# A change to a kernel

A Trainium2 kernel in raw Bass. Each change is traced through the code before it is run; then its result is given, and at the end why.

## The inputs

From the reference program:

~~~python
kernel_name = 'mk_prb_d2_jaxref_r4_0341c4'
~~~

The reference program's inputs, by name, type and shape:

~~~text
L0_attn_hidden_states: float32 [1, 4096, 256]
L0_attn_c_attn_w: float32 [256, 768]
L0_attn_c_attn_b: float32 [768]
L0_attn_c_proj_w: float32 [256, 256]
L0_attn_c_proj_b: float32 [256]
L0_ffn_kernel: bfloat16 [256, 256]
L0_ffn_input_scale: float32 [1]
L0_ffn_kernel_scale: float32 [1]
L0_ffn_bias: bfloat16 [256]
L1_attn_Wqkv: float32 [256, 768]
L1_attn_Wproj: float32 [256, 256]
L1_ffn_n1_w: float32 [256]
L1_ffn_n2_w: float32 [256]
L1_ffn_wq: float32 [256, 256]
L1_ffn_wk: float32 [256, 256]
L1_ffn_wv: float32 [256, 256]
L1_ffn_wo: float32 [256, 256]
L1_ffn_qn_w: float32 [16]
L1_ffn_kn_w: float32 [16]
L1_ffn_gate_w: float32 [4, 256]
L1_ffn_e0_up: float32 [512, 256]
L1_ffn_e0_down: float32 [256, 512]
L1_ffn_e1_w1: float32 [512, 256]
L1_ffn_e1_w2: float32 [512, 256]
L1_ffn_e1_down: float32 [256, 512]
L1_ffn_e2_l1: float32 [512, 256]
L1_ffn_e2_l2: float32 [512, 512]
L1_ffn_e2_l3: float32 [512, 512]
L1_ffn_e2_l4: float32 [256, 512]
L1_ffn_e3_down: float32 [256, 256]
L1_ffn_e3_up: float32 [512, 256]
L1_ffn_e3_out: float32 [256, 512]
~~~

## The kernel

This version passes the check below. Parts that the changes do not touch are left out, as marked.

~~~python
from contextlib import ExitStack
import numpy as np
import concourse.bass as bass
from concourse import mybir
F32 = mybir.dt.float32
BF16 = mybir.dt.bfloat16
F16 = mybir.dt.float16
U32 = mybir.dt.uint32
F32R = mybir.dt.float32r
ALU = mybir.AluOpType
ACT = mybir.ActivationFunctionType
AX = mybir.AxisListType
P = 128
TOKENS, DIM = 4096, 256
HEADS, HEAD_DIM = 16, 16
STRIP = 512
STRIPS = TOKENS // STRIP
BLOCKS = STRIP // P
DC = DIM // P
GROUP = 4
GROUPS = HEADS // GROUP
GCOL = 32
TERMS = ((0, 0), (0, 1), (1, 0))
TROWS = len(TERMS) * HEAD_DIM
MROWS = 2
SROWS = TROWS + MROWS
HALF = P // 2
PAIRS = GROUP // 2
SCALE = HEAD_DIM ** -0.5
STRIDE = 8
NSTR = TOKENS // STRIDE
NEG0 = -10000.0 / SCALE
NEG1 = -1e30
LN_EPS = 1e-5
RMS_EPS = 1.1920929e-07
MASKED = 64
KEPT = DIM - MASKED
# ... lines 38 to 43 stand in the diff
    def __init__(self, engine, sem):
        self.engine, self.sem, self.n = engine, sem, 0
    def then(self, instruction):
        instruction.then_inc(self.sem, 1)
        self.n += 1
    def settle(self):
        self.engine.wait_ge(self.sem, self.n)
def rows_of(dram, strip):
# ... lines 52 to 55 left out
def products(pe, out_ap, left, right, chunks):
    pairs = [(l, r, c) for c in range(chunks) for l, r in ((0, 0), (0, 1), (1, 0))]
    for n, (l, r, c) in enumerate(pairs):
        m = pe.matmul(out_ap, left(l, c), right(r, c), start=(n == 0), stop=(n == len(pairs) - 1))
    return m
def _build(nc, ctx, d, out):
    pe, dve, act, pool, sp = nc.tensor, nc.vector, nc.scalar, nc.gpsimd, nc.sync
    def sem(name):
        return ctx.enter_context(nc.semaphore(name))
    def sbuf(stack, name, shape, dt=F32):
        return stack.enter_context(nc.sbuf_tensor(name, shape, dt))
# ... lines 67 to 71 left out
    parts_d = [[scratch(f"parts_scratch{a}_{s}", (QK, TOKENS)) for s in range(2)] for a in range(3)]
# ... lines 73 to 75 left out
    psum = ctx.enter_context(nc.psum_tensor("psum", [P, 8, 512], F32))
# ... lines 77 to 79 left out
    chain, pool_chain = Chain(dve, sem("dve_chain")), Chain(pool, sem("pool_chain"))
# ... lines 81 to 87 left out
    def stage_end(finals):
        for engine in (pe, dve, act, pool, sp):
            for last_sem, value in finals:
                engine.wait_ge(last_sem, value)
# ... lines 92 to 99 left out
    with ExitStack() as st1:
# ... lines 101 to 115 left out
        stage = [sbuf(st1, f"stage1_{i}", [P, 3 * DIM]) for i in range(DC)]
# ... lines 117 to 144 left out
        def embed_sp():
# ... lines 146 to 157 left out
            for c in range(DC):
                sp.dma_start(stage[c][:], w_view[:, c, :]).then_inc(stage_in[c], 16)
# ... lines 160 to 228 left out
        def embed_act():
# ... lines 230 to 232 left out
            def high(s):
# ... lines 234 to 237 left out
                act.activation(xt[s % 2][0][:], pair(3 * s), ACT.Copy).then_inc(xt_high_set, 1)
            def square(n, width):
# ... lines 240 to 242 left out
                act.activation(q8_c[:, :, 0:width], q8_a[:, :, 0:width], ACT.Square).then_inc(squared, 1)
            def square_nans(n, width):
                act.wait_ge(marked, n + 1)
                act.activation(q8_c[:, :, 0:width], q8_c[:, :, 0:width], ACT.Square).then_inc(nan_squared, 1)
# ... lines 247 to 251 left out
            for s in range(STRIPS):
                for b in range(BLOCKS):
# ... lines 254 to 257 left out
                    act.activation(qkns[s % 2][:, b, :], psum[:, 4 + i % 2, :], ACT.Copy).then_inc(qk_copied, 1)
# ... lines 259 to 274 left out
                for half in range(2):
# ... lines 276 to 278 left out
                    act.activation(ys[half][:].rearrange("p b n -> p (b n)"), psum[:, 6 + half, :], ACT.Copy,
                                   scale=product8[:, 0:1]).then_inc(y_copied, 1)
        def embed_dve():
            ve, sd, rs, t = (small[:, i, :] for i in range(4))
            def norm(s):
# ... lines 284 to 291 left out
                dve.tensor_scalar(ve, mv[:, :, 1], LN_EPS, None, ALU.add).then_inc(var_ready, 1)
# ... lines 293 to 318 left out
            def find_nans(n, width):
                c = q8_c[:, :, 0:width]
                dve.wait_ge(squared, n + 1)
                dve.tensor_scalar(c, c, FP8_FIRST_NAN ** 2, 3e38, ALU.is_ge, ALU.mult).then_inc(marked, 1)
            def write(n, width, out_tile):
                dve.wait_ge(rounded, n + 1)
                dve.wait_ge(nan_squared, n + 1)
                dve.scalar_tensor_tensor(out=out_tile, in0=q8_c[:, :, 0:width], scalar=0.0, in1=q8_a[:, :, 0:width],
                                         op0=ALU.mult, op1=ALU.add).then_inc(quantised, 1)
# ... lines 328 to 336 left out
            for c in range(DC):
# ... lines 338 to 340 left out
                dve.tensor_tensor(wqkv[1][:, c, :], stage[c][:], wqkv[0][:, c, :].bitcast(F32), ALU.subtract).then_inc(wqkv_split, 1)
# ... lines 342 to 350 left out
            for s in range(STRIPS):
                vt = ves[s % 2]
                for half in range(2):
# ... lines 354 to 356 left out
                    for i in range(2):
                        b = 2 * half + i
                        dve.tensor_tensor(
                            vt[:, b, :].rearrange("p (h n) -> p h n", n=GCOL)[:, :, 0:HEAD_DIM],
                            psum[:, 6 + half, i * DIM:(i + 1) * DIM].rearrange("p (h n) -> p h n", n=HEAD_DIM),
                            bqkv[:, QK:QK + DIM].rearrange("p (h n) -> p h n", n=HEAD_DIM), ALU.add).then_inc(v_biased, 1)
# ... lines 363 to 380 left out
                for half in range(2):
# ... lines 382 to 387 left out
                    dve.tensor_tensor(x_half, x_half, y[:], ALU.add).then_inc(summed, 1)
                if s + 1 < STRIPS:
                    quantise(s + 1)
        def embed_pool():
# ... lines 392 to 394 left out
            def base(s):
                pool.wait_ge(normed, s + 1)
                x = xs[s % 3]
                for b in range(BLOCKS):
                    m = pool.tensor_tensor(x[:, b, :], x[:, b, :], bproj[:], ALU.add)
# ... lines 400 to 406 left out
        embed_pe()
        embed_act()
        embed_dve()
        embed_pool()
        stage_end([(gemm8_done, 2 * STRIPS), (y_copied, 2 * STRIPS), (summed, 2 * STRIPS), (part_low_set, 2 * STRIPS), (ones_stored, 16),
                   (v_stored[0], 64 * 4), (v_stored[1], 64 * 4), (parts_stored, 32 * STRIPS),
                   (base_stored[0], 16 * 3), (base_stored[1], 16 * 3), (base_stored[2], 16 * 2)])
    queries_in, ao_stored = [sem(f"queries_in{i}") for i in range(8)], [sem(f"aos_stored{i}") for i in range(2)]
# ... lines 415 to 432 stand in the diff
            if n >= len(units) - STRIPS:
                return sizes[n] + 4
            return min(max(sizes) + 4, 10 + int((2 * BLOCKS * (ends[n] - sizes[n])) ** 0.5))
        order = []
        ahead = [(n, t) for n in range(len(units)) for t in tiles_of(n)]
        at = 0
        def emit_tiles(goal):
            nonlocal at
            while at < min(goal, len(ahead)):
                n, tile = ahead[at]
                first_tile = at == 0 or ahead[at - 1][0] != n
                if first_tile:
                    order.append(("queries", n + 1, None))
                order.append(("tile", n, tile))
                of_unit = at - 4 * (ends[n] - sizes[n])
                if of_unit == 5 and n >= 1:
                    order.append(("hand", n - 1, None))
                at += 1
                if at == 4 * ends[n]:
                    order.append(("negate", n, None))
                    if n == len(units) - 1:
                        order.append(("hand", n, None))
        for n in range(len(units)):
            emit_tiles(4 * (ends[n] - sizes[n] + lead(n)))
            emit_tiles(4 * ends[n] + 6)
            order.append(("unit", n, None))
            for c in range(sizes[n]):
                m = ends[n] - sizes[n] + c
                emit_tiles(4 * (m + lead(n)) + 2)
                for h in range(GROUP):
                    order.append(("score", n, (m, c, h)))
                    if n >= 1 and c == 1 and h == 3:
                        order.append(("out", n - 1, None))
                    if h % 2 == 1:
                        emit_tiles(4 * (m + lead(n)) + (2, 4)[h // 2])
                if c >= 1:
# ... lines 469 to 478 stand in the diff
            masks_in, bias_set = sem(f"masks_{stage}_in"), sem(f"after_bias_{stage}_set")
            side_filled, side_freed = sem(f"side_filled_{stage}"), sem(f"side_freed_{stage}")
# ... lines 481 to 490 stand in the diff
            neg_rows = [sbuf(st, f"neg_rows_{stage}_{i}", [MROWS * GROUP * BLOCKS, P], F32R) for i in range(2)]
            outs = [sbuf(st, f"outs_{stage}_{i}", [P, STRIP]) for i in range(2)]
            recips = [sbuf(st, f"recips_{stage}_{i}", [P, BLOCKS, GROUP]) for i in range(2)]
            aos = [sbuf(st, f"aos_{stage}_{i}", [P, BLOCKS, GROUP * HEAD_DIM]) for i in range(2)]
# ... lines 495 to 500 stand in the diff
                halves = [(eye2, "c_ident_bf"), (tri_key2, "c_tri_key")]
            if sparse:
                after_add = sbuf(st, "after_add", [P, 2 * NSTR - P // STRIDE], F16)
                str_keys = [sbuf(st, f"str_keys_{i}", [P, PAIRS, NSTR], F32R) for i in range(2)]
                str_values = [sbuf(st, f"str_values_{i}", [P, NSTR // P, GROUP * GCOL]) for i in range(2)]
                mask_q = sbuf(st, "mask_q", [P, P // STRIDE], F16)
                eye2 = sbuf(st, "eye2_h", [P, 2, P], F16)
                mask_k2 = sbuf(st, "mask_k2", [P, 2, 2 * P * STRIDE - STRIP], F16)
                after_bias = sbuf(st, "after_bias", [P, 1])
                tri0_q2 = sbuf(st, "tri0_q2", [P, 2, P], F16)
                tri0_k2 = sbuf(st, "tri0_k2", [P, 2, P], F16)
# ... lines 512 to 514 left out
            def load_keys(queue, group, tokens, loaded):
                a, g = groups[group]
                for odd in range(2):
                    for i, (_, part) in enumerate(TERMS):
                        src = parts_d[a][part][DIM + g * GROUP * HEAD_DIM:DIM + (g + 1) * GROUP * HEAD_DIM, tokens]
                        first_row = odd * HALF + i * HEAD_DIM
                        queue.dma_start(keys[group % 2][first_row:first_row + HEAD_DIM, :, tokens].bitcast(F32),
                                        src.rearrange("(h o e) t -> o e h t", o=2, e=HEAD_DIM)[odd]).then_inc(loaded, 16)
            def load_values(queue, group):
                a, g = groups[group]
                queue.dma_start(values[group % 2][:], v_d[a][g].rearrange("(b p) n -> p b n", p=P)).then_inc(values_in[group % 2], 16)
                if sparse:
                    queue.dma_start(str_values[group % 2][:], v_d[a][g].rearrange("(c p e) n -> p c e n", p=P, e=STRIDE)
                                    [:, :, STRIDE - 1, :]).then_inc(str_in[group % 2], 16)
            def attend_sp():
                def load_queries(n):
                    a, g, j = units[n]
                    if n >= held:
                        sp.wait_ge(weighed, ends[n - held])
                    for odd in range(2):
                        for i, (part, _) in enumerate(TERMS):
                            src = parts_d[a][part][g * GROUP * HEAD_DIM:(g + 1) * GROUP * HEAD_DIM, j * STRIP:(j + 1) * STRIP]
                            first_row = odd * HALF + i * HEAD_DIM
                            sp.dma_start(queries[n % held][first_row:first_row + HEAD_DIM, :, :].bitcast(F32),
                                         src.rearrange("(h o e) t -> o e h t", o=2, e=HEAD_DIM)[odd]).then_inc(queries_in[n % 8], 16)
                def load_split(i):
                    tiles, loaded, chunks = splits
                    src, high, _ = chunks[i]
                    if i >= 2:
                        sp.wait_ge(split_done, i - 1)
                    sp.dma_start(tiles[i % 2][:, 0:high.shape[1]], src).then_inc(loaded[i % 2], 16)
                for tile, name in masks:
                    sp.dma_start(tile[:], d[name]).then_inc(masks_in, 16)
                for tile, name in halves:
                    for odd in range(2):
                        sp.dma_start(tile[odd * HALF:(odd + 1) * HALF, :, :], d[name][:, 0:tile.shape[2]].rearrange("(a r) n -> r a n", r=HALF)).then_inc(masks_in, 16)
                for tile in keys:
                    for odd in range(2):
                        first_row = odd * HALF + TROWS
                        sp.dma_start(tile[first_row:first_row + MROWS, :, :].bitcast(F32), ones_d).then_inc(masks_in, 16)
                if sparse:
                    load_keys(sp, 0, slice(0, TOKENS), first_keys_in)
                    load_queries(0)
                else:
                    load_keys(sp, 0, slice(0, STRIP), first_keys_in)
                    load_queries(0)
                for kind, n, what in order:
                    if kind == "queries" and n < len(units):
                        load_queries(n)
# ... lines 564 to 577 stand in the diff
                group = n // STRIPS
                if group == 0:
                    pe.wait_ge(first_keys_in, 96)
                    if not sparse and n >= 1:
                        pe.wait_ge(keys_in[0], 96)
                else:
                    pe.wait_ge(keys_in[group % 2], 96 * (group // 2 + (1 if group % 2 or not sparse else 0)))
            def attend_pe():
                def rows(h, n):
                    return slice(h % 2 * HALF, h % 2 * HALF + n)
                def add_masks(banks, mask, start, stop):
                    for part in range(2):
                        for odd, bank in banks:
                            own = slice(odd * HALF, (odd + 1) * HALF)
                            addend = mask[own, part, :]
                            if bank.shape[1] > addend.shape[1]:
                                addend = addend.unsqueeze(1).broadcast_to([HALF, BLOCKS, P])
                            m = pe.matmul(bank, eye2[own, part, :], addend, start=start and part == 0, stop=stop and part == 1)
                    return m
                pe.wait_ge(masks_in, 16 * mask_loads)
                for kind, n, what in order:
                    if kind not in ("tile", "hand", "out", "unit", "score", "weigh"):
                        continue
                    a, g, j = units[n]
                    k, q = keys[n // STRIPS % 2], queries[n % held]
                    v = values[n // STRIPS % 2]
                    if kind in ("tile", "hand", "out"):
# ... lines 605 to 611 stand in the diff
                            pe.wait_ge(queries_in[n % 8], 128 * ((past + n) // 8) + 96)
                            wait_keys(n)
                            if sparse:
                                pe.wait_ge(compacted, 2 * (n // STRIPS + 1))
                        if kc == "strided":
                            m = pe.matmul(bank, q[rows(h, TROWS), h // 2, b * P:(b + 1) * P], str_keys[n // STRIPS % 2][rows(h, TROWS), h // 2, :],
                                          start=True, stop=True)
                        elif kc == "local":
                            add_masks([(h, bank)], tri0_q2, True, False)
                            for i in range(PAIRS):
                                for block in (b, b + 1):
# ... lines 623 to 628 stand in the diff
                                          k[rows(h, TROWS), h // 2, kc * STRIP:kc * STRIP + width], start=True, stop=True)
                        m.then_inc(side_filled, 1)
                    elif kind == "hand":
                        pe.wait_ge(negated, past + n + 1)
                        pe.transpose(bank[0:MROWS * GROUP * BLOCKS, 0:P], neg_parts[n % 2][:].bitcast(F32).rearrange("p o s h b -> p (o s h b)"),
                                     ident[:]).then_inc(side_filled, 1)
                    elif kind == "out":
                        pe.wait_ge(pv_copied, past + n + 1)
                        for b in range(BLOCKS):
                            m = pe.transpose(bank[:, b * P:(b + 1) * P], outs[n % 2][:, b * P:(b + 1) * P], ident[:])
                        m.then_inc(side_filled, 1)
                    elif kind == "unit":
                        pe.wait_ge(queries_in[n % 8], 128 * ((past + n) // 8 + 1))
                    elif kind == "score":
                        m_at, c, h = what
                        i = 2 * m_at + h // 2
                        at2 = 2 * (i % 2)
                        if h % 2 == 0 and i >= 2:
                            pe.wait_ge(exp_done, i - 1)
                        if h % 2 == 0:
                            continue
                        pair = [psum[:, at2, :], psum[:, at2 + 1, :]]
                        if not sparse:
                            diagonal = c >= BLOCKS * j
                            first_col = max(0, c - BLOCKS * j) * P
                            for odd in range(2):
                                own, full = rows(odd, SROWS), pair[odd]
                                m = pe.matmul(full[:, first_col:STRIP], k[own, h // 2, c * P:(c + 1) * P], q[own, h // 2, first_col:STRIP],
# ... lines 657 to 659 left out
                        elif c < NSTR // P:
                            before = j * STRIP - c * P * STRIDE
                            partly = -STRIP < before < P * STRIDE
                            for odd in range(2):
                                own, full = rows(odd, SROWS), pair[odd]
                                m = pe.matmul(full, str_keys[n // STRIPS % 2][own, h // 2, c * P:(c + 1) * P], q[own, h // 2, :],
                                              start=True, stop=not partly)
                            if partly:
                                m = add_masks(list(enumerate(pair)), mask_k2[:, :, before:before + STRIP], False, True)
                        else:
                            add_masks(list(enumerate(pair)), tri0_k2, True, False)
                            for b in range(BLOCKS):
                                at = j * STRIP + b * P
                                for odd, full in enumerate(pair):
                                    own = rows(odd, SROWS)
                                    m = pe.matmul(full[:, b * P:(b + 1) * P], k[own, h // 2, at:at + P], q[own, h // 2, b * P:(b + 1) * P],
                                                  start=False, stop=(b == BLOCKS - 1))
                        m.then_inc(scored, 1)
                    else:
                        m_at, c = what
                        if c == 0:
                            pe.wait_ge(values_in[n // STRIPS % 2], 16 * (n // STRIPS // 2 + 1))
                            if sparse:
                                pe.wait_ge(str_in[n // STRIPS % 2], 16 * (n // STRIPS // 2 + 1))
                            if n >= 1:
                                pe.wait_ge(pv_copied, past + n)
                        pe.wait_ge(exp_done, 2 * m_at + 2)
                        local = sparse and c == NSTR // P
                        for b in (range(BLOCKS) if local else (None,)):
                            for h in range(GROUP):
                                own_rows = slice(h * GCOL, (h + 1) * GCOL)
                                if local:
                                    cols, vt = slice(b * P, (b + 1) * P), v[:, BLOCKS * j + b, own_rows]
                                elif sparse:
# ... lines 694 to 700 stand in the diff
            def attend_act():
                def compact(group):
                    if group == 0:
                        act.wait_ge(first_keys_in, 96)
                        act.wait_ge(masks_in, 16 * mask_loads)
                    else:
                        act.wait_ge(keys_in[group % 2], 96 * (group // 2 + group % 2))
                    if group >= 2:
                        act.wait_ge(weighed, ends[STRIPS * (group - 1) - 1])
                    for odd in range(2):
                        own = slice(odd * HALF, odd * HALF + SROWS)
                        act.activation(str_keys[group % 2][own, :, :], keys[group % 2][own, :, STRIDE - 1::STRIDE].bitcast(F32),
                                       ACT.Copy).then_inc(compacted, 1)
# ... lines 714 to 739 stand in the diff
                    chain.then(dve.memset(after_add[:, 0:NSTR - P // STRIDE], 0.0))
                    chain.then(dve.memset(after_add[:, NSTR:], NEG0))
                    dve.wait_ge(masks_in, 16 * mask_loads)
                    chain.then(dve.tensor_copy(after_add[:, NSTR - P // STRIDE:NSTR], mask_q[:]))
                else:
                    chain.then(dve.memset(causal_add[:], 0.0))
                    chain.settle()
                    chain.then(dve.tensor_copy(causal_add[:, STRIP - P:STRIP], tri_query[:]))
                chain.settle()
                for kind, n, what in order:
                    if kind == "tile":
                        kc, h, b = what
# ... lines 752 to 757 stand in the diff
                            if kc == "strided":
                                first = (STRIPS * BLOCKS - 1 - BLOCKS * j - b) * P // STRIDE
                                mask = after_add[:, first:first + NSTR]
# ... lines 761 to 787 stand in the diff
                        dve.tensor_tensor(low, negs, high.bitcast(F32), ALU.subtract).then_inc(negated, 1)
                    elif kind == "hand":
                        e = side_at[kind, n, what]
                        dve.wait_ge(side_filled, e + 1)
                        if n >= 2:
                            dve.wait_ge(queries_in[(n - 2) % 8], 128 * ((past + n - 2) // 8 + 1))
                        dve.tensor_copy(neg_rows[n % 2][:], psum[0:MROWS * GROUP * BLOCKS, 5 + e % 3, 0:P]).then_inc(side_freed, 1)
                    elif kind == "out":
                        e = side_at[kind, n, what]
                        bank, r = psum[:, 5 + e % 3, :], recips[n % 2]
                        dve.wait_ge(side_filled, e + 1)
                        turned = bank.rearrange("p (b h n) -> p b h n", b=BLOCKS, n=GCOL)
                        chain.then(dve.reciprocal(r[:], turned[:, :, :, HEAD_DIM]))
                        chain.settle()
                        if n >= 2:
                            dve.wait_ge(ao_stored[n % 2], 16 * ((past + n) // 2))
                        dve.tensor_tensor(aos[n % 2][:].rearrange("p b (h n) -> p b h n", h=GROUP), turned[:, :, :, 0:HEAD_DIM],
                                          r[:].unsqueeze(3).broadcast_to([P, BLOCKS, GROUP, HEAD_DIM]), ALU.mult).then_inc(side_freed, 1)
            def attend_pool():
                tiles, loaded, chunks = splits
                def load(group):
                    if group == 1:
                        pool.wait_ge(weighed, ends[0])
                    else:
# ... lines 812 to 835 stand in the diff
    stage3 = [sbuf(middle_early, f"stage3_{i}", [P, 3 * DIM]) for i in range(2)]
    attend((0,), "sparse", (stage3, [sem(f"stage3_in{i}") for i in range(2)], [
        chunk for name, src, n_out in (("wproj0", d["L0_attn_c_proj_w"], DIM), ("w_rotary", d["L1_attn_Wqkv"], 3 * DIM),
                                       ("w_moe_qkv", d["moe_qkv"], 3 * DIM))
        for chunk in matrix(middle_early, name, src, DIM, n_out)]), 0)
    with middle_early, ExitStack() as st3:
        weights_in = sem("middle_weights_in")
        base_in, ao_in = ([sem(f"{k}{i}") for i in range(2)] for k in ("base_in", "ao0_in"))
# ... lines 844 to 948 left out
        def middle_pe():
            def wait_pair(kind, n, half):
                at = pair_at[kind, n, half]
                if at >= 2:
                    user, k, which = pair_users[at - 2]
# ... lines 954 to 1045 left out
        def middle_act():
# ... lines 1047 to 1051 left out
            def high_attention(s):
# ... lines 1053 to 1055 left out
                act.activation(aot[0][:], pair("ao", s, 0), ACT.Copy).then_inc(ao_high_set, 1)
            def high_x(s):
                for half in range(2):
# ... lines 1059 to 1061 left out
                    act.activation(xts[half][0][:], pair("x", s, half), ACT.Copy).then_inc(x_high_set, 1)
            def copy_v(s, a, half):
# ... lines 1064 to 1066 left out
                for i in range(2):
                    act.activation(ves[a - 1][:, 2 * half + i, :].rearrange("p (h n) -> p h n", n=GCOL)[:, :, 0:HEAD_DIM],
                                   psum[:, 6 + half, i * DIM:(i + 1) * DIM].rearrange("p (h n) -> p h n", n=HEAD_DIM),
                                   ACT.Copy).then_inc(v_copied, 1)
            def make_parts(s, a):
# ... lines 1072 to 1074 left out
                for half in range(2):
                    act.wait_ge(parts_turned, 2 * k + half + 1)
                    act.activation(parts[k % 2][0][:, 2 * half:2 * half + 2, :], pair("parts", k, half), ACT.Copy).then_inc(part_high_set, 1)
# ... lines 1078 to 1082 left out
            for s in range(STRIPS):
# ... lines 1084 to 1090 left out
                for b in range(BLOCKS):
# ... lines 1092 to 1094 left out
                    act.activation(qkns[u % 3][:, b, :], psum[:, 4 + b % 2, :], ACT.Copy).then_inc(head_copied, 1)
# ... lines 1096 to 1109 left out
        def middle_dve():
            def norm_scale(kind, s, which, var, eps):
                ve, sd, rs, t = (which[:, i, :] for i in range(4))
                dve.tensor_scalar(ve, var, eps, None, ALU.add).then_inc(var_ready, 1)
# ... lines 1114 to 1122 left out
            def residual(s):
                x, xn = xs[s % 2], xns[s % 2]
                dve.wait_ge(base_in[s % 2], 16 * (s // 2 + 1))
                for half in range(2):
                    dve.wait_ge(x1_done, 2 * s + half + 1)
                    x_half = x[:, 2 * half:2 * half + 2, :]
                    dve.tensor_tensor(x_half, x_half, psum[:, 6 + half, :].rearrange("p (b n) -> p b n", b=2), ALU.add).then_inc(x1_summed, 1)
# ... lines 1130 to 1163 left out
            def rotate(s):
                for b in range(BLOCKS):
# ... lines 1166 to 1170 left out
                    bank, t, r = psum[:, 4 + b % 2, :], sines[n % 2], rots[n % 2]
# ... lines 1172 to 1174 left out
                    for two in range(2):
                        dve.tensor_tensor(t4[:, :, :, two], q4[:, :, :, 1 - two],
                                          s4[:, :, two].unsqueeze(1).broadcast_to([P, 2 * HEADS, HEAD_DIM // 2]), ALU.mult).then_inc(turned_set, 1)
                    dve.tensor_tensor(r[:].rearrange("p (h n) -> p h n", n=HEAD_DIM), bank.rearrange("p (h n) -> p h n", n=HEAD_DIM),
                                      cos[:, blk, :].unsqueeze(1).broadcast_to([P, 2 * HEADS, HEAD_DIM]), ALU.mult).then_inc(rotated, 1)
            def sum_heads(s, b):
                n = BLOCKS * s + b
                dve.wait_ge(head_squared, n + 1)
                dve.tensor_reduce(hms[s % 2][:, b, :], squares[n % 2][:].rearrange("p (h n) -> p h n", n=HEAD_DIM), AX.X, ALU.add).then_inc(head_summed, 1)
            def scale_heads(s):
# ... lines 1185 to 1190 left out
                dve.tensor_tensor(q3, q3, rs.unsqueeze(2).broadcast_to([P, BLOCKS * 2 * HEADS, HEAD_DIM]), ALU.mult).then_inc(scaled, 1)
# ... lines 1192 to 1229 left out
        def middle_pool():
# ... lines 1231 to 1240 left out
            for s in range(STRIPS):
                for b in range(BLOCKS):
# ... lines 1243 to 1246 left out
                    pool.tensor_tensor(qkns[2 * s % 3][:, b, :], rots[n % 2][:], sines[n % 2][:], ALU.add).then_inc(rot_added, 1)
                for b in range(BLOCKS):
# ... lines 1249 to 1252 left out
                    pool.tensor_tensor(squares[n % 2][:], qkns[(2 * s + 1) % 3][:, b, :], qkns[(2 * s + 1) % 3][:, b, :], ALU.mult).then_inc(head_squared, 1)
# ... lines 1254 to 1280 left out
    with ExitStack() as st5:
# ... lines 1282 to 1308 left out
        for name, n_in, n_out, first_col in (
                ("e0_down", HID, DIM, MASKED), ("e2_l2", HID, HID, 0), ("e1_down", HID, DIM, MASKED), ("e3_down", DIM, DIM, 0),
                ("e2_l3", HID, HID, 0), ("e3_up", DIM, HID, 0), ("e2_l4", HID, DIM, MASKED), ("e3_out", HID, DIM, MASKED)):
# ... lines 1312 to 1318 left out
        for name, _, _, n_out, _, gate in layers:
# ... lines 1320 to 1365 left out
        def experts_pe():
# ... lines 1367 to 1403 left out
            def hidden(s, layer):
                name, source, n_in, n_out, _, gate = layers[layer]
# ... lines 1406 to 1457 left out
        def experts_act():
            def combine(s):
# ... lines 1460 to 1462 left out
                act.activation(a2t[:], turn_bank, ACT.Copy).then_inc(features_set, 1)
# ... lines 1464 to 1466 left out
                act.activation(a1t[:], turn_bank, ACT.Copy).then_inc(features_set, 1)
                act.wait_ge(var_ready, s + 1)
                act.activation(small[:, 1, :], small[:, 0, :], ACT.Sqrt).then_inc(rooted, 1)
            def high_norm(s):
# ... lines 1471 to 1474 left out
                act.activation(xft[0][:], turn_bank, ACT.Copy).then_inc(features_set, 1)
            def router(s):
                act.wait_ge(logit_ready, s + 1)
                act.activation(prob[:], logit[:], ACT.Exp).then_inc(prob_ready, 1)
            def hidden(s, layer):
                name, _, _, n_out, func, gate = layers[layer]
# ... lines 1481 to 1500 left out
        def experts_dve():
# ... lines 1502 to 1504 left out
            def combine(s):
                xa = xas[s % 2]
                dve.wait_ge(xa_in[s % 2], 16 * (s // 2 + 1))
                for half in range(2):
# ... lines 1509 to 1511 left out
                    dve.tensor_tensor(kept, kept, o_bank(k)[:, 0:2 * KEPT].rearrange("p (b n) -> p b n", b=2), ALU.add).then_inc(o_freed, 1)
# ... lines 1513 to 1517 left out
                dve.tensor_scalar(ve, ms[:], RMS_EPS, None, ALU.add).then_inc(var_ready, 1)
# ... lines 1519 to 1532 left out
                for half in range(2):
# ... lines 1534 to 1536 left out
                    dve.tensor_tensor(x_half, x_half, o_bank(k).rearrange("p (b n) -> p b n", b=2), ALU.add).then_inc(o_freed, 1)
# ... lines 1538 to 1540 left out
                dve.tensor_tensor(xa[:], xa[:], x1[:], ALU.add).then_inc(summed, 1)
# ... lines 1542 to 1544 left out
            def router(s):
# ... lines 1546 to 1563 left out
                own = prob[:].unsqueeze(3).broadcast_to([P, BLOCKS, EXPERTS, EXPERTS])
# ... lines 1565 to 1587 left out
            def hidden(s, layer):
                name, _, _, n_out, _, gate = layers[layer]
# ... lines 1590 to 1604 left out
                for f in range(n_out):
# ... lines 1606 to 1608 left out
                    if gate:
                        u = per_h * s + first_h[layer] + 2 * f + 1
                        dve.wait_ge(h_done, u + 1)
                        dve.tensor_tensor(g[:], g[:], h_bank(u), ALU.mult).then_inc(gated, 1)
# ... lines 1613 to 1616 left out
            def expert_out(s, e):
                xa = xas[s % 2]
                for b in range(BLOCKS):
# ... lines 1620 to 1626 left out
                    dve.scalar_tensor_tensor(out=kept, in0=o_bank(k)[:, 0:KEPT], scalar=wts[s % 2][:, b, e:e + 1],
                                             in1=kept, op0=ALU.mult, op1=ALU.add).then_inc(o_freed, 1)
# ... lines 1629 to 1670 left out
def shape_constants(bf16):
    part = np.arange(P)[:, None]
    col = np.arange(P)[None, :]
    key_after = (part > col)
    own = np.arange(P // STRIDE)[None, :]
# ... lines 1676 to 1718 left out
~~~

## The check

Each version is built for the chip and then run in the instruction-level simulator with its race detector on. The run must end, and the outputs must be finite and agree with the reference within bounds. A version can fail by a data race, a semaphore race, a deadlock, NaN or inf, wrong values, a read of memory that it has not written, or a refusal by the build. The simulator fills memory that was never written with NaN and refuses most reads of bytes that still belong to an earlier tile. The race detector takes semaphore waits and drains, with what follows from them, as order. Queue order serves between TensorE's matmuls and transposes, except in the row-tile case below; on another engine it does not order a compute instruction's write after an earlier compute instruction's read, whatever the distance. It also counts as data races, when nothing orders them, two engines on one PSUM bank and 32-partition quadrant, reads included; two matmuls from different row tiles of one tiling mode into one bank and quadrant; and two Pool instructions in which different Q7 cores both read or both write the same 16 partitions, the cores being counted from each operand's start partition. A wait on an engine's compute instruction covers its earlier compute instructions. Most reads of SBUF or PSUM bytes last written under another tensor's name are refused, padding included.

## Change 1, to the kernel above

~~~diff
--- before.py
+++ after.py
@@ -38,6 +38,7 @@
 QK = 2 * DIM
 FP8_FIRST_NAN = 480.0
 EXPERTS = 4
+MERGE_FROM = 4
 HID = 512
 HC = HID // P
 class Chain:
@@ -415,18 +416,40 @@
     pv_copied, negated = sem("pv_copied"), sem("negated")
     def attend(jobs, stage, splits, past):
         sparse = jobs == (0,)
-        held = 4 if sparse else 8
+        held = 4 if sparse else 7
         groups = [(a, g) for a in jobs for g in range(GROUPS)]
         units = [(a, g, j if n % 2 == 0 else STRIPS - 1 - j) for n, (a, g) in enumerate(groups) for j in range(STRIPS)]
         sizes = [NSTR // P + 1 if sparse else BLOCKS * (j + 1) for _, _, j in units]
         ends = list(np.cumsum(sizes).tolist())
         total = ends[-1]
+        def merged(n):
+            return not sparse and units[n][2] >= MERGE_FROM
         def tiles_of(n):
             j = units[n][2]
             if sparse:
                 return [("strided", 2 * i + odd, b) for i in range(PAIRS) for b in range(BLOCKS) for odd in range(2)] + [
                     ("local", odd, b) for b in range(0, BLOCKS, 2) for odd in range(2)]
-            return [(kc, 2 * i + odd, b) for kc in range(j + 1) for i in range(PAIRS) for b in range(BLOCKS) for odd in range(2)]
+            if not merged(n):
+                return [(kc, 2 * i + odd, b) for kc in range(j + 1) for i in range(PAIRS) for b in range(BLOCKS) for odd in range(2)]
+            merges = [(2 * i + odd, b) for odd in range(2) for i in range(PAIRS) for b in range(BLOCKS)]
+            plain = [[(kc, 2 * i + odd, b) for kc in range(2, j + 1) for i in range(PAIRS) for b in range(BLOCKS)] for odd in range(2)]
+            quads = sizes[n]
+            tiles, begun, ended = [], 0, 0
+            for quad in range(quads):
+                over = begun
+                if begun < len(merges) and quad * len(merges) // (quads - 1) >= begun:
+                    h, b = merges[begun]
+                    tiles += [plain[1 - h % 2].pop(0), ("minus", h, b)]
+                    begun += 1
+                else:
+                    tiles += [plain[0].pop(0), plain[1].pop(0)]
+                if ended < over:
+                    h, b = merges[ended]
+                    tiles += [("over", h, b), plain[1 - h % 2].pop(0)]
+                    ended += 1
+                else:
+                    tiles += [plain[0].pop(0), plain[1].pop(0)]
+            return tiles
         def lead(n):
             if sparse:
                 return sizes[0] + 2
@@ -469,10 +492,22 @@
                     order.append(("weigh", n, (m - 1, c - 1)))
             order.append(("weigh", n, (m, c)))
         order.append(("out", len(units) - 1, None))
-        side_at = {}
+        side_at, side_users, freed_at, minus_at, over_at, masked_at = {}, [], {}, {}, {}, {}
         for kind, n, what in order:
             if kind in ("tile", "hand", "out"):
-                side_at[kind, n, what] = len(side_at)
+                user = kind, n, what
+                side_at[user] = len(side_at)
+                side_users.append(user)
+                if kind == "tile" and what[0] == "minus":
+                    minus_at[n, what[1:]] = len(minus_at)
+                else:
+                    freed_at[user] = len(freed_at)
+                if kind == "tile" and what[0] == "over":
+                    over_at[n, what[1:]] = len(over_at)
+                if kind == "tile" and what[0] in ("strided", units[n][2]):
+                    masked_at[n, what] = len(masked_at)
+        masked_tiles, over_tiles = list(masked_at), list(over_at)
+        assert over_tiles == list(minus_at)
         with ExitStack() as st:
             keys_in, values_in, str_in = ([sem(f"{k}_{stage}_in{i}") for i in range(2)] for k in ("keys", "values", "strided"))
             first_keys_in = sem(f"first_keys_{stage}_in")
@@ -481,10 +516,11 @@
             scored, exp_done, weighed = (sem(f"{k}_{stage}") for k in ("scored", "exp_done", "weighed"))
             split_done = sem(f"split_{stage}")
             compacted = sem("strided_keys_set") if sparse else None
+            negkeys_set, exceeded = (None, None) if sparse else (sem("negkeys_set"), sem("exceeded"))
             keys = [sbuf(st, f"keys_{stage}_{i}", [P, PAIRS, TOKENS], F32R) for i in range(2)]
             values = [sbuf(st, f"values_{stage}_{i}", [P, TOKENS // P, GROUP * GCOL]) for i in range(2)]
             queries = [sbuf(st, f"queries_{stage}_{i}", [P, PAIRS, STRIP], F32R) for i in range(held)]
-            probs = [sbuf(st, f"probs_{stage}_{i}", [P, 2, STRIP]) for i in range(6)]
+            probs = [sbuf(st, f"probs_{stage}_{i}", [P, 2, STRIP]) for i in range(4)]
             maxes = [sbuf(st, f"maxes_{stage}_{i}", [P, GROUP * BLOCKS, STRIPS]) for i in range(2)]
             neg = sbuf(st, f"neg_{stage}", [P, GROUP * BLOCKS])
             neg_parts = [sbuf(st, f"neg_parts_{stage}_{i}", [P, 2, MROWS, PAIRS, BLOCKS], F32R) for i in range(2)]
@@ -495,6 +531,8 @@
             masks = []
             masked_scores = [sbuf(st, f"masked_scores_{stage}_{i}", [P, STRIP]) for i in range(2)]
             if not sparse:
+                negkeys = [sbuf(st, f"negkeys_{i}", [P, PAIRS, STRIP], F32R) for i in range(2)]
+                excess = [sbuf(st, f"excess_{i}", [P, STRIP]) for i in range(2)]
                 causal_add = sbuf(st, "causal_add", [P, STRIP], BF16)
                 eye2 = sbuf(st, "eye2_bf", [P, 2, P], BF16)
                 tri_key2 = sbuf(st, "tri_key2", [P, 2, P], BF16)
@@ -564,14 +602,14 @@
                     elif kind == "unit" and n < len(splits[2]):
                         load_split(n)
                     elif kind == "hand":
-                        sp.wait_ge(side_freed, side_at[kind, n, what] + 1)
+                        sp.wait_ge(side_freed, freed_at[kind, n, what] + 1)
                         for odd in range(2):
                             first_row, rows = odd * HALF + TROWS, MROWS * PAIRS * BLOCKS
                             sp.dma_start(queries[n % held][first_row:first_row + MROWS, :, :].bitcast(F32).rearrange("s h (b p) -> s (h b) p", p=P),
                                          neg_rows[n % 2][odd * rows:(odd + 1) * rows, :].bitcast(F32)).then_inc(queries_in[n % 8], 16)
                     elif kind == "out":
                         a, g, j = units[n]
-                        sp.wait_ge(side_freed, side_at[kind, n, what] + 1)
+                        sp.wait_ge(side_freed, freed_at[kind, n, what] + 1)
                         cols = slice(g * GROUP * HEAD_DIM, (g + 1) * GROUP * HEAD_DIM)
                         sp.dma_start(rows_of(ao_d[a], j)[:, :, cols], aos[n % 2][:]).then_inc(ao_stored[n % 2], 16)
             def wait_keys(n):
@@ -605,7 +643,11 @@
                         e = side_at[kind, n, what]
                         bank = psum[:, 5 + e % 3, :]
                         if e >= 3:
-                            pe.wait_ge(side_freed, e - 2)
+                            user = side_users[e - 3]
+                            if user in freed_at:
+                                pe.wait_ge(side_freed, freed_at[user] + 1)
+                            else:
+                                pe.wait_ge(exceeded, minus_at[user[1], user[2][1:]] + 1)
                     if kind == "tile":
                         kc, h, b = what
                         if what == tiles_of(n)[0]:
@@ -623,6 +665,16 @@
                                     own, col = j * STRIP + block * P, (2 * i + block - b) * P
                                     m = pe.matmul(bank[:, col:col + P], q[rows(h, TROWS), i, block * P:(block + 1) * P],
                                                   k[rows(h, TROWS), i, own:own + P], start=False, stop=(i == PAIRS - 1 and block > b))
+                        elif kc == "minus":
+                            if h == 0 and b == 0:
+                                pe.wait_ge(negkeys_set, 2 * (n // STRIPS + 1))
+                            pe.matmul(bank, q[rows(h, TROWS), h // 2, b * P:(b + 1) * P], k[rows(h, TROWS), h // 2, 0:STRIP],
+                                      start=True, stop=False)
+                            m = pe.matmul(bank, q[rows(h, TROWS), h // 2, b * P:(b + 1) * P],
+                                          negkeys[n // STRIPS % 2][rows(h, TROWS), h // 2, :], start=False, stop=True)
+                        elif kc == "over":
+                            m = pe.matmul(bank, q[rows(h, TROWS), h // 2, b * P:(b + 1) * P], k[rows(h, TROWS), h // 2, STRIP:2 * STRIP],
+                                          start=True, stop=True)
                         else:
                             width = (b + 1) * P if kc == j else STRIP
                             m = pe.matmul(bank[:, 0:width], q[rows(h, TROWS), h // 2, b * P:(b + 1) * P],
@@ -694,7 +746,7 @@
                                     cols, vt = slice(0, STRIP), str_values[n // STRIPS % 2][:, c, own_rows]
                                 else:
                                     cols, vt = slice(max(0, c - BLOCKS * j) * P, STRIP), v[:, c, own_rows]
-                                m = pe.matmul(psum[own_rows, 4, cols], vt, probs[(2 * m_at + h // 2) % 6][:, h % 2, cols],
+                                m = pe.matmul(psum[own_rows, 4, cols], vt, probs[(2 * m_at + h // 2) % 4][:, h % 2, cols],
                                               start=(c == 0), stop=(c == sizes[n] - 1 and b in (None, BLOCKS - 1)),
                                               skip_group_check=True)
                         m.then_inc(weighed, 1)
@@ -714,26 +766,36 @@
                 if sparse:
                     compact(0)
                     act.wait_ge(bias_set, 1)
-                for n, (a, g, j) in enumerate(units):
-                    if sparse and n % STRIPS == STRIPS - 3 and n // STRIPS + 1 < len(groups):
+                for kind, n, what in order:
+                    if kind == "queries":
+                        continue
+                    a, g, j = units[n]
+                    if kind == "unit" and sparse and n % STRIPS == STRIPS - 3 and n // STRIPS + 1 < len(groups):
                         compact(n // STRIPS + 1)
-                    for c in range(sizes[n]):
-                        m_at = ends[n] - sizes[n] + c
+                    elif kind == "tile" and what[0] == "minus":
+                        e, i = side_at[kind, n, what], minus_at[n, what[1:]]
+                        act.wait_ge(side_filled, e + 1)
+                        if i >= 2:
+                            last_n, (h, b) = over_tiles[i - 2]
+                            act.wait_ge(side_freed, freed_at["tile", last_n, ("over", h, b)] + 1)
+                        act.activation(excess[i % 2][:], psum[:, 5 + e % 3, :], ACT.Relu).then_inc(exceeded, 1)
+                    elif kind == "score" and what[2] % 2 == 1:
+                        m_at, c, h = what
                         first_col = 0 if sparse else max(0, c - BLOCKS * j) * P
                         hidden = sparse and c < NSTR // P and j * STRIP - c * P * STRIDE <= -STRIP
                         extra = {"bias": after_bias[:, 0:1]} if hidden else {}
-                        for half in range(2):
-                            i = 2 * m_at + half
-                            at2 = 2 * (i % 2)
-                            act.wait_ge(scored, i + 1)
-                            if i >= 6 and half == 0:
-                                act.wait_ge(weighed, m_at - 2)
-                            act.activation(probs[i % 6][:, :, first_col:STRIP], psum[:, at2:at2 + 2, first_col:STRIP],
-                                           ACT.Exp, scale=SCALE, **extra).then_inc(exp_done, 1)
-                    act.wait_ge(weighed, ends[n])
-                    if n >= 2:
-                        act.wait_ge(side_filled, side_at["out", n - 2, None] + 1)
-                    act.activation(outs[n % 2][:], psum[:, 4, :], ACT.Copy).then_inc(pv_copied, 1)
+                        i = 2 * m_at + h // 2
+                        at2 = 2 * (i % 2)
+                        act.wait_ge(scored, i + 1)
+                        if i >= 4 and h == 1:
+                            act.wait_ge(weighed, m_at - 1)
+                        act.activation(probs[i % 4][:, :, first_col:STRIP], psum[:, at2:at2 + 2, first_col:STRIP],
+                                       ACT.Exp, scale=SCALE, **extra).then_inc(exp_done, 1)
+                    elif kind == "weigh" and what[0] == ends[n] - 1:
+                        act.wait_ge(weighed, ends[n])
+                        if n >= 2:
+                            act.wait_ge(side_filled, side_at["out", n - 2, None] + 1)
+                        act.activation(outs[n % 2][:], psum[:, 4, :], ACT.Copy).then_inc(pv_copied, 1)
             def attend_dve():
                 if sparse:
                     dve.memset(after_bias[:], NEG0 * SCALE).then_inc(bias_set, 1)
@@ -752,6 +814,8 @@
                         a, g, j = units[n]
                         e = side_at[kind, n, what]
                         bank, mx = psum[:, 5 + e % 3, :], maxes[n % 2]
+                        if kc == "minus":
+                            continue
                         dve.wait_ge(side_filled, e + 1)
                         if kc in ("strided", j):
                             width, mask = STRIP, None
@@ -761,27 +825,35 @@
                             else:
                                 width = (b + 1) * P
                                 mask = causal_add[:, STRIP - width:STRIP]
-                            if e >= 2:
-                                dve.wait_ge(side_freed, e - 1)
-                            m = dve.tensor_tensor_reduce(out=masked_scores[e % 2][:, 0:width], in0=bank[:, 0:width], in1=mask, scale=1.0, scalar=-3e38,
-                                                         op0=ALU.add, op1=ALU.max,
-                                                         accum_out=mx[:, h * BLOCKS + b, 0:1] if sparse else mx[:, h * BLOCKS + b, kc:kc + 1])
+                            t = masked_at[n, what]
+                            if t >= 2:
+                                last_n, last_what = masked_tiles[t - 2]
+                                dve.wait_ge(side_freed, freed_at["tile", last_n, last_what] + 1)
+                            col = 0 if sparse else kc - merged(n)
+                            m = dve.tensor_tensor_reduce(out=masked_scores[t % 2][:, 0:width], in0=bank[:, 0:width], in1=mask, scale=1.0, scalar=-3e38,
+                                                         op0=ALU.add, op1=ALU.max, accum_out=mx[:, h * BLOCKS + b, col:col + 1])
+                        elif kc == "over":
+                            i = over_at[n, (h, b)]
+                            dve.wait_ge(exceeded, i + 1)
+                            m = dve.tensor_tensor_reduce(out=excess[i % 2][:], in0=bank, in1=excess[i % 2][:], scale=1.0, scalar=-3e38,
+                                                         op0=ALU.add, op1=ALU.max, accum_out=mx[:, h * BLOCKS + b, 0:1])
                         elif kc == "local":
                             m = dve.tensor_reduce(mx[:].rearrange("p (h o b) s -> p o h b s", o=2, b=BLOCKS)[:, h, :, b:b + 2, 1],
                                                   bank.rearrange("p (h b n) -> p h b n", h=PAIRS, b=2), AX.X, ALU.max)
                         else:
-                            m = dve.tensor_reduce(mx[:, h * BLOCKS + b, kc:kc + 1], bank, AX.X, ALU.max)
+                            col = kc - merged(n)
+                            m = dve.tensor_reduce(mx[:, h * BLOCKS + b, col:col + 1], bank, AX.X, ALU.max)
                         m.then_inc(side_freed, 1)
                     elif kind == "negate":
                         a, g, j = units[n]
                         mx, n3 = maxes[n % 2], neg_parts[n % 2]
-                        dve.wait_ge(side_freed, side_at["tile", n, tiles_of(n)[-1]] + 1)
+                        dve.wait_ge(side_freed, freed_at["tile", n, tiles_of(n)[-1]] + 1)
                         if n >= 2:
                             dve.wait_ge(side_filled, side_at["hand", n - 2, None] + 1)
                         high = n3[:, :, 0].rearrange("p o h b -> p h o b")
                         low = n3[:, :, 1].rearrange("p o h b -> p h o b")
                         negs = neg[:].rearrange("p (h o b) -> p h o b", o=2, b=BLOCKS)
-                        chain.then(dve.tensor_reduce(neg[:], mx[:, :, 0:2 if sparse else j + 1], AX.X, ALU.max, negate=True))
+                        chain.then(dve.tensor_reduce(neg[:], mx[:, :, 0:2 if sparse else j + 1 - merged(n)], AX.X, ALU.max, negate=True))
                         chain.settle()
                         chain.then(dve.tensor_copy(high, negs))
                         chain.settle()
@@ -812,24 +884,38 @@
                         pool.wait_ge(weighed, ends[STRIPS * (group - 1) - 1])
                     load_keys(pool, group, slice(0, TOKENS), keys_in[group % 2])
                     load_values(pool, group)
+                def negate(group):
+                    pool.wait_ge(keys_in[group % 2], 96 * (group // 2 + 1))
+                    for odd in range(2):
+                        own = slice(odd * HALF, odd * HALF + TROWS)
+                        pool.tensor_scalar(negkeys[group % 2][own, :, :], keys[group % 2][own, :, STRIP:2 * STRIP].bitcast(F32),
+                                           -1.0, None, ALU.mult).then_inc(negkeys_set, 1)
+                    pool.wait_ge(negkeys_set, 2 * (group + 1))
                 if not sparse:
                     load_keys(pool, 0, slice(STRIP, TOKENS), keys_in[0])
                 load_values(pool, 0)
+                if not sparse:
+                    negate(0)
                 load(1)
+                if not sparse:
+                    negate(1)
                 for i, (src, high, low) in enumerate(chunks):
                     part = tiles[i % 2][:, 0:high.shape[1]]
                     pool.wait_ge(loaded[i % 2], 16 * (i // 2 + 1))
                     pool_chain.then(pool.tensor_copy(high, part))
                     pool_chain.settle()
                     pool.tensor_tensor(low, part, high.bitcast(F32), ALU.subtract).then_inc(split_done, 1)
+                pool.wait_ge(split_done, len(chunks))
                 for group in range(2, len(groups)):
                     load(group)
+                    if not sparse:
+                        negate(group)
             attend_sp()
             attend_pe()
             attend_act()
             attend_dve()
             attend_pool()
-            stage_end([(side_freed, len(side_at)), (side_filled, len(side_at)), (weighed, total), (pv_copied, past + len(units)),
+            stage_end([(side_freed, len(freed_at)), (side_filled, len(side_at)), (weighed, total), (pv_copied, past + len(units)),
                        (ao_stored[0], 16 * ((past + len(units)) // 2)), (ao_stored[1], 16 * ((past + len(units)) // 2)),
                        (split_done, len(splits[2]))])
     middle_early = ExitStack()
~~~

### Trace

1. The diff, in order.
- MERGE_FROM = 4.
- `held` 8→7 in the dense stage; `merged(n)`; a new `tiles_of` with "minus" and "over" tiles.
- `side_at` is split: `freed_at` (all but minus), `minus_at`, `over_at`, `masked_at`.
- New semaphores negkeys_set and exceeded; probs 6→4; new negkeys[2] and excess[2].
- SP waits use `freed_at`.
- PE bank reuse (banks 5-7) waits on side_freed or exceeded; two new tile kinds.
- ACT walks `order` and adds the Relu.
- DVE skips minus, reduces over, and moves the maxes columns and the masked_scores slots.
- Pool adds `negate(group)` and a split_done wait.
- stage_end counts len(freed_at).

2. Tile list, j=4. quads = 20, merges = 16, and each `plain` list has 3·2·4 = 24 tiles. Quad 0: begun=1, `over`=0, so both plain lists pop. Quad 1: 16//19=0, no minus; over 0 comes out. Quad 2: minus 1, no over. Quad 3: minus 2, over 1. Quad 10: minus 8, over 7. Quad 18: 288//19=15 gives minus 15. Quad 19: over 15, then a plain tile. Of 40 half-slots 32 take one plain tile and 8 take two: 32+16 = 48 = 24+24, so no pop from an empty list. For general j, 16+8(j+1)-32 = 8(j-1) per list, which matches. The total is 16(j+1) tiles, matching `4 * ends[n]`. The last tile is plain or over, so `freed_at["tile", n, tiles_of(n)[-1]]` exists. The assertion compares (n,(h,b)) lists in equal order and holds.

3. Arithmetic. Minus leaves S0−S1 in the bank (start=True, then start=False, same row tile, 512 columns). Relu gives max(S0−S1,0); over adds S1, giving max(S0,S1). Both key strips lie before the diagonal because j≥4. Columns: over → 0, kc → kc−1, last is j−1; negate reads `0:j+1-1`. All are written. Rounding only shifts the softmax offset slightly.

4. Bank reuse. Is a bank taken while ACT or DVE still reads it? User e−3 is either in `freed_at`, whose numbers follow DVE's issue order because DVE skips exactly the minus tiles, or is a minus, for which `exceeded` ≥ its index + 1. One reader per bank, always after side_filled e+1. The Trainium skill calls the ScalarE and VectorE queues strict FIFO, so the counts are met in order. Closed.

5. excess slots. ACT writes excess[i%2] after over i−2 is freed; DVE reads and rewrites it in place after `exceeded` i+1, then signals side_freed. Is over i−2 earlier in `order` than minus i? At most one merge begins per quad, and its over comes in the next quad, so i−2 ends by the quad before. Across units all overs are finished. No cycle, and no unordered access.

6. masked_scores. Slot t%2 waits for masked tile t−2 through its freed number. t counts only strided or diagonal tiles, the only users. Good in both stages.

7. ACT order. Exp is taken at odd h: h=1 → i=2m, h=3 → i=2m+1, the positions where PE increments scored. probs: slot i%4 was last used by chunk m−2; `weighed` ≥ m−1 covers chunks 0..m−2. For m=2 the wait is 1. Weigh m−2 stands in `order` before score m. PE's `exp_done, i - 1` refers to earlier exps. The copy at the last weigh matches `what[0] == ends[n] - 1`; out n comes later. Every wait points backward.
Sparse compact at "unit" 8g+5: tiles reach about m+8 chunks with units of 5, so unit 8g+8's first tile is emitted while unit 8g+6 runs, after that compact.

8. held=7. Can SP block on a queries load that its own later work must release? load_queries(n'+1), emitted at n's first tile, waits ends[n'−6]. At most the goal is chunk m+37 (lead 36, plus 4 tiles). Valley sizes are 16,12,8,4,4,8,12,16. At the end of the 16-unit, 12+8+4+4+8=36 chunks lie ahead and unit u+6 starts exactly at ends+36; the goal excludes it. At the end of the first 12-unit, 8+4+4+8+12=36, again excluded. So n'−u ≤ 5 and n'−6 ≤ u−1, whose weighs are already in `order`. The seven slots also cover the row writes of the hand DMA, since SP waited before loading that slot. The eight queries_in semaphores keep their 128-per-unit count.

9. negkeys. Rows 0:48 and 64:112 are written by Pool, the rows `rows(h, TROWS)` reads. Key data: group 0 loads STRIP onward on keys_in[0] (96); negate waits 96·1; group 2 waits 192, group 3 waits 192 on the other. All equal full counts. PE waits negkeys_set 2·(group+1) at the first minus (0,0) of each merged unit. The rewrite for group g+2 follows load's wait on the weighs of group g, behind all its tiles. The tensors are in SBUF, legal for Pool; the F32R output is like the existing `high` copy.

10. Pool cores. The odd=1 half starts at partition 64, so counted cores 0-2 handle 64-111, while a full-height copy uses cores 4-6 there. Could they overlap? negate ends with `pool.wait_ge(negkeys_set, 2 * (group + 1))` before the split copies, and `pool.wait_ge(split_done, len(chunks))` stands before negate(2). The two halves touch different partitions. The Trainium skill says program order does not keep Q7 cores together and that a semaphore wait is the remedy; these are such waits. The preceding stage's final waits are left out.

11. Progress of Pool. negate(0) depends only on DMA already issued; negate(1) on load(1), released by ends[0]. The new split_done wait follows a loop that already required every chunk. A lead of 37 chunks is far below the 144 chunks of a dense group, so tiles never demand a group whose load waits on them.

12. Space, dense: minus 4096 (queries), minus 8192 (probs), plus 8192 (negkeys), plus 4096 (excess): net zero bytes per partition. Sparse shrinks by 8192. Two more semaphores; the total cannot be formed from the printed lines. The Trainium skill places Relu in every activation set.

13. Weighing. Slots, counts and the schedule all close. The riskiest new access is Pool's 64-start negation beside full-height copies, closed by the negkeys_set and split_done waits; next is the seven-slot query ring, closed by an exact 36-chunk margin. No printed line leads to a failure, so the forecast is a pass, with residual doubt about the semaphore total and the omitted lines.

Verdict before the run: it passes the check (chance of passing: 86 in 100).

### Result

The version passed the check. It also gave the right result on a Trainium2 chip.

## Why change 1 passed

A near version failed with a data race:

~~~text
RaceCondition: Serialization hazard (Pool instruction with Q7 core 0 reading SBUF partitions 64-79 then Pool instruction with Q7 core 4 reading SBUF partitions 64-79): the earlier instruction is Pool instruction #226 and engine Pool is only synchronized with Pool instructions through #208 when the current instruction issues; two Q7 cores both reading, or both writing, the same 16 SBUF partitions at the same time can corrupt data and hang the Pool engine (seen on trn2 hardware). Make the Pool engine wait for the earlier instruction's completion before it issues the current one.
Earlier instruction:
[cut]
~~~

From that version to this one:

~~~diff
--- before.py
+++ after.py
@@ -891,4 +891,5 @@
                         pool.tensor_scalar(negkeys[group % 2][own, :, :], keys[group % 2][own, :, STRIP:2 * STRIP].bitcast(F32),
                                            -1.0, None, ALU.mult).then_inc(negkeys_set, 1)
+                    pool.wait_ge(negkeys_set, 2 * (group + 1))
                 if not sparse:
                     load_keys(pool, 0, slice(STRIP, TOKENS), keys_in[0])
@@ -905,4 +906,5 @@
                     pool_chain.settle()
                     pool.tensor_tensor(low, part, high.bitcast(F32), ALU.subtract).then_inc(split_done, 1)
+                pool.wait_ge(split_done, len(chunks))
                 for group in range(2, len(groups)):
                     load(group)
~~~

The place most easily broken is the handover on Pool between `negate` and the full-height work. For `odd=1` the operands start at partition 64 and span 48 rows, so cores counted from that start are 0, 1 and 2 on 64-79, 80-95 and 96-111. The split's `pool.tensor_copy(high, part)` starts at 0, so core 4 reads 64-79. The deciding rule comes from the message: two Q7 cores may not both read, or both write, the same 16 partitions at once, and Pool must wait for the earlier instruction. The Trainium skill's GPSIMD page adds that consecutive Pool instructions are no barrier between cores.

The near version lacked both added waits. Its message, core 0 reading 64-79 and then core 4 reading 64-79, fits a negation followed by a split copy; likely #226 is the `odd=1` half of `negate(1)`, just before the split loop. `pool.wait_ge(negkeys_set, 2 * (group + 1))` closes that: after `negate(1)` the count is 4.

`pool.wait_ge(split_done, len(chunks))` guards the reverse handover, from the last full-height subtraction to `negate(2)`. The message does not show that pair, and no run of a version lacking only this wait is shown. The version passed the check and gave the right result on the chip.

The trace in hindsight. The forecast was right. Step 10 decided it: it counted cores 0-2 against 4-6 on partitions 64-111 and closed both handovers with the two waits that the near version lacked. Recounted: 48 plain tiles for j=4, the 36-chunk margins for seven query slots, 96 and 192 on `keys_in`, 144 chunks in a dense group, and a net change of 0 bytes in the dense stage. Step 10 left the preceding stage's final waits open, and step 12 the semaphore total; the build and the clean run settle these for this version.

To carry over. When a change adds Pool compute on operands that start at a partition other than 0, count the Q7 cores from each operand's start and look for a Pool wait on the earlier instruction's completion at each switch to or from full-height Pool work.
